# Pre-attention layernorm: per-batch normalisation moved from VectorE to ScalarE through a precomputed shift, with related start-up and wait edits

A Trainium2 kernel in raw Bass, reviewed for correctness before it was run.

## The reference

~~~python
import numpy as np
import jax
import jax.numpy as jnp
def _softmax(x, axis=-1):
    return jax.nn.softmax(x, axis=axis)
def _gelu(x):
    return jax.nn.gelu(x, approximate=True)
def _silu(x):
    return jax.nn.silu(x)
def _sigmoid(x):
    return jax.nn.sigmoid(x)
def _layernorm(x, axis=-1, eps=1e-05):
    m = jnp.mean(x, axis=axis, keepdims=True)
    v = jnp.var(x, axis=axis, keepdims=True)
    return (x - m) / jnp.sqrt(v + eps)
def _scatter_add(tgt, idx, src, axis=0):
    return tgt.at[idx].add(src)
def _segment_sum(src, seg, n):
    return jax.ops.segment_sum(src, seg, n)
kernel_name = 'mk_seq_preln_d1_jaxref_r8_4eab13'
def setup_inputs(seed: int=0):
    np.random.seed(seed)
    _w = jnp.asarray
    def _L0_attn_setup():
        import jax, jax.numpy as jnp
        import numpy as np
        EMBED_DIM = 128
        BLOCK_SIZE = 256
        key = jax.random.key(seed)
        kx, kk, kq, kv = jax.random.split(key, 4)
        s = 1.0 / np.sqrt(EMBED_DIM)
        x = jax.random.normal(kx, (4, BLOCK_SIZE, EMBED_DIM), dtype=jnp.float32)
        Wk = jax.random.uniform(kk, (EMBED_DIM, EMBED_DIM), jnp.float32, -s, s)
        Wq = jax.random.uniform(kq, (EMBED_DIM, EMBED_DIM), jnp.float32, -s, s)
        Wv = jax.random.uniform(kv, (EMBED_DIM, EMBED_DIM), jnp.float32, -s, s)
        return {'x': x, 'Wk': Wk, 'Wq': Wq, 'Wv': Wv}
    _L0_attn_in = _L0_attn_setup()
    def _L0_ffn_setup():
        import jax, jax.numpy as jnp
        import numpy as np
        B, S, DIM = (2, 256, 128)
        HID = 256
        E, NSH, TOPK = (8, 2, 2)
        def _ffn(x, w1, w2, w3):
            return jax.nn.silu(x @ w1.T) * (x @ w3.T) @ w2.T
        key = jax.random.key(seed)
        ks = jax.random.split(key, 8)
        sc = 0.02
        return {'x': jax.random.normal(ks[0], (B, S, DIM), jnp.float32), 'router_w': jax.random.normal(ks[1], (E, DIM), jnp.float32) * sc, 'expert_bias': jnp.zeros((E,), jnp.float32), 'w1': jax.random.normal(ks[2], (E, HID, DIM), jnp.float32) * sc, 'w3': jax.random.normal(ks[3], (E, HID, DIM), jnp.float32) * sc, 'w2': jax.random.normal(ks[4], (E, DIM, HID), jnp.float32) * sc, 'sw1': jax.random.normal(ks[5], (NSH, HID, DIM), jnp.float32) * sc, 'sw3': jax.random.normal(ks[6], (NSH, HID, DIM), jnp.float32) * sc, 'sw2': jax.random.normal(ks[7], (NSH, DIM, HID), jnp.float32) * sc}
    _L0_ffn_in = _L0_ffn_setup()
    _d = {'L0_attn_x': _L0_attn_in['x'], 'L0_attn_Wk': _L0_attn_in['Wk'], 'L0_attn_Wq': _L0_attn_in['Wq'], 'L0_attn_Wv': _L0_attn_in['Wv'], 'L0_ffn_router_w': _L0_ffn_in['router_w'], 'L0_ffn_expert_bias': _L0_ffn_in['expert_bias'], 'L0_ffn_w1': _L0_ffn_in['w1'], 'L0_ffn_w3': _L0_ffn_in['w3'], 'L0_ffn_w2': _L0_ffn_in['w2'], 'L0_ffn_sw1': _L0_ffn_in['sw1'], 'L0_ffn_sw3': _L0_ffn_in['sw3'], 'L0_ffn_sw2': _L0_ffn_in['sw2']}
    _x0 = _d['L0_attn_x']
    _d['L0_attn_x'] = jax.random.normal(jax.random.fold_in(jax.random.key(seed), 1), (4, 1024, 128), dtype=_x0.dtype)
    del _x0
    return _d
def reference(L0_attn_x, L0_attn_Wk, L0_attn_Wq, L0_attn_Wv, L0_ffn_router_w, L0_ffn_expert_bias, L0_ffn_w1, L0_ffn_w3, L0_ffn_w2, L0_ffn_sw1, L0_ffn_sw3, L0_ffn_sw2):
    def _L0_attn_ref(x, Wk, Wq, Wv):
        import jax, jax.numpy as jnp
        import numpy as np
        EMBED_DIM = 128
        BLOCK_SIZE = 256
        B, T, C = x.shape
        K = jnp.einsum('btc,kc->btk', x, Wk)
        Q = jnp.einsum('btc,kc->btk', x, Wq)
        V = jnp.einsum('btc,kc->btk', x, Wv)
        scores = jnp.einsum('bqc,bkc->bqk', Q, K) / jnp.sqrt(jnp.float32(C))
        causal = jnp.tril(jnp.ones((T, T), dtype=bool))
        scores = jnp.where(causal, scores, -jnp.inf)
        weights = jax.nn.softmax(scores, axis=-1)
        out = jnp.einsum('bqk,bkc->bqc', weights, V)
        return out
    def _L0_ffn_ref(x, router_w, expert_bias, w1, w3, w2, sw1, sw3, sw2):
        import jax, jax.numpy as jnp
        import numpy as np
        B, S, DIM = (2, 256, 128)
        HID = 256
        E, NSH, TOPK = (8, 2, 2)
        def _ffn(x, w1, w2, w3):
            return jax.nn.silu(x @ w1.T) * (x @ w3.T) @ w2.T
        bs, sl, d = x.shape
        xf = x.reshape(-1, d)
        shared = jnp.zeros_like(xf)
        for i in range(sw1.shape[0]):
            shared = shared + _ffn(xf, sw1[i], sw2[i], sw3[i])
        logits = xf @ router_w.T + expert_bias
        rw, sel = jax.lax.top_k(logits, TOPK)
        rw = jax.nn.softmax(rw.astype(jnp.float32), axis=-1).astype(x.dtype)
        onehot = jax.nn.one_hot(sel, E, dtype=x.dtype)
        combine = jnp.einsum('tk,tke->te', rw, onehot)
        def body(acc, ew):
            e1, e3, e2, cw = ew
            acc = acc + cw[:, None] * _ffn(xf, e1, e2, e3)
            return (acc, None)
        out, _ = jax.lax.scan(body, jnp.zeros_like(xf), (w1, w3, w2, combine.T))
        out = out + shared
        return out.reshape(bs, sl, -1)
    x = L0_attn_x
    x = x + _L0_attn_ref(_layernorm(x, axis=-1), L0_attn_Wk, L0_attn_Wq, L0_attn_Wv)
    x = x + _L0_ffn_ref(_layernorm(x, axis=-1), L0_ffn_router_w, L0_ffn_expert_bias, L0_ffn_w1, L0_ffn_w3, L0_ffn_w2, L0_ffn_sw1, L0_ffn_sw3, L0_ffn_sw2)
    return x
_drawn_inputs = setup_inputs
def setup_inputs(seed=0):
    import zlib
    import numpy as np
    out = dict(_drawn_inputs(seed))
    spreads = {'L0_ffn_expert_bias': (0.0, 0.8)}
    factors = {'L0_ffn_router_w': 8.0,
     'L0_ffn_w1': 8.0,
     'L0_ffn_w3': 8.0,
     'L0_ffn_w2': 8.0,
     'L0_ffn_sw1': 4.847,
     'L0_ffn_sw3': 4.826,
     'L0_ffn_sw2': 4.836}
    for name, (base, spread) in spreads.items():
        noise = np.random.default_rng([zlib.crc32(name.encode()), seed]).standard_normal(out[name].shape)
        drawn = base * np.exp(spread * noise) if base else spread * noise
        out[name] = jnp.asarray(drawn.astype(out[name].dtype))
    for name, factor in factors.items():
        out[name] = (out[name] * factor).astype(out[name].dtype)
    return out
~~~

## The kernel before

This version passed the check below.

Parts that the change does not touch are left out, as marked.

~~~python
from contextlib import ExitStack
import concourse.bass as bass
from concourse import mybir
F32 = mybir.dt.float32
F32R = mybir.dt.float32r
BF16 = mybir.dt.bfloat16
I32 = mybir.dt.int32
U32 = mybir.dt.uint32
ALU = mybir.AluOpType
ACT = mybir.ActivationFunctionType
AXX = mybir.AxisListType.X
P = 128
CREDIT = 3
EPS = 1e-5
MASKED = -3.0e38
def done(n):
    return n + 1 + CREDIT
class Chain:
    def __init__(self, eng, sem, per):
        self.eng, self.sem, self.per = eng, sem, per
    def start(self, n):
        self.base, self.k = CREDIT + n * self.per, 0
# ... lines 23 to 33 left out
def build(nc, x, wk, wq, wv, router_w, expert_bias, w1, w3, w2, sw1, sw3, sw2, out, xbuf, ybuf):
    B, T, C = x.shape
    E, HID, _ = w1.shape
    NSH = sw1.shape[0]
    NX = NSH + E
    NTOK = B * T
    NT = NTOK // P
    TB = T // P
    KTOP = 2
    REGION = NTOK + P
    ROW = C + 2
    SLOTS = 4 * -(-((KTOP * NTOK + E * (P - 1)) // P) // 4)
    PAIRS = SLOTS // 2
    SPARE = SLOTS - KTOP * NTOK // P
    GT = 4
    NG = NT // GT
    WCOLS = 2 * HID + HID // P * C
    WBLK = WCOLS // P
    SCALE = float(C) ** -0.5
# ... lines 53 to 55 left out
    with ExitStack() as ctx:
        def sb(name, shape, dt=F32):
            return ctx.enter_context(nc.sbuf_tensor(name, shape, dt))
        def sem(name):
            return ctx.enter_context(nc.semaphore(name))
# ... lines 61 to 63 left out
        raw = [sb(f"raw{n}", [P, WBLK, P]) for n in range(2)]
        wqkv = sb("wqkv", [P, 3, C])
        rw_raw = sb("rw_raw", [P, C])
        bias_col = sb("bias_col", [E, 1])
        SM = 3 * C
        sm_hi = sb("sm_hi", [P, SM], F32R)
        sm_lo = sb("sm_lo", [P, SM], F32R)
        ident = sb("ident", [P, P])
        ident_b = sb("ident_b", [P, P], BF16)
        ones_b = sb("ones_b", [P, P], BF16)
        upper_b = sb("upper_b", [P, P], BF16)
        mask_b = sb("mask_b", [P, P], BF16)
        mhalf = sb("mhalf", [P, TB])
        iota_e = sb("iota_e", [P, E])
        region0 = sb("region0", [P, E])
        padrow = sb("padrow", [P, ROW])
        row_id = sb("row_id", [P, KTOP, NT], I32)
        stats = sb("stats", [P, TB, 6])
        mv = sb("mv", [P, TB, 2])
        veps = sb("veps", [P, TB])
        rstd = sb("rstd", [P, TB])
        xn = sb("xn", [P, TB, C])
        xT_hi = sb("xT_hi", [P, T], F32R)
        xT_lo = sb("xT_lo", [P, T], F32R)
        yT_hi = sb("yT_hi", [P, T], F32R)
        yT_lo = sb("yT_lo", [P, T], F32R)
        v_hi = sb("v_hi", [P, T], F32R)
        v_lo = sb("v_lo", [P, T], F32R)
        prob = [sb(f"prob{n}", [P, T]) for n in range(2)]
        pT_hi = [sb(f"pT_hi{n}", [P, T], F32R) for n in range(2)]
        pT_lo = [sb(f"pT_lo{n}", [P, T], F32R) for n in range(2)]
        nmax = sb("nmax", [P, TB])
        rsum = sb("rsum", [P, TB])
        rinv = sb("rinv", [P, TB])
        stats2 = sb("stats2", [P, TB, 6])
        mv2 = sb("mv2", [P, TB, 2])
        veps2_p = sb("veps2_p", [P, TB + NT])
        veps2 = veps2_p[:, TB:]
        mean2_p = sb("mean2_p", [P, TB + NT])
        mean2 = mean2_p[:, TB:]
        rstd2_p = sb("rstd2_p", [P, TB + NT])
        rstd2 = rstd2_p[:, TB:]
        shift2 = sb("shift2", [P, NT])
# ... lines 107 to 150 left out
        NC = 8
        CT = NT // NC
        RING = 4
# ... lines 154 to 157 left out
        ps = ctx.enter_context(nc.psum_tensor("ps", [P, 8 * 512], F32))
        def bank(n, cols=512, first=0):
            return ps[:, n * 512 + first:n * 512 + first + cols]
        def tile_of(a, t):
            return a[:, bass.ds(t, 1), :].rearrange("p o c -> p (o c)")
        WHALF = WCOLS // 2
        def w_halves(a, b, j):
            return a[:, bass.ds(NSH + 2 * b + j // 2, 1), j % 2 * WHALF:(j % 2 + 1) * WHALF].rearrange("p o c -> p (o c)")
        ORDER = [n // 2 if n % 2 == 0 else TB - 1 - n // 2 for n in range(TB)]
# ... lines 167 to 169 left out
                return [(1, 0, i + 1)]
            return [(4, 0, 4), (5, 4, i + 1)]
        FILL_BANK = (7, 1, 7, 1, 4, 5)
        CH = [sum(len(chunks(m)) for m in range(k)) for k in range(TB)]
        NCH = CH[-1] + len(chunks(TB - 1))
        def halves(a, k):
            return a.rearrange("p (s h) -> p s h", s=2)[:, :, k * HID:(k + 1) * HID]
        def alone(eng):
            eng.sem_inc(S["passed"], 1)
        s_x0 = sem("s_x0")
        s_x1 = sem("s_x1")
        s_small = sem("s_small")
        s_raw = [sem(f"s_raw{n}") for n in range(2)]
        s_pad0 = sem("s_pad0")
        s_rows = [sem(f"s_rows{n}") for n in range(2)]
        s_padw = sem("s_padw")
        s_xg = [sem(f"s_xg{n}") for n in range(4)]
        s_yw = [sem(f"s_yw{n}") for n in range(4)]
        s_yb = [sem(f"s_yb{n}") for n in range(NC)]
        s_out = [sem(f"s_out{n}") for n in range(2)]
        names = ("c_fin row1 wfT wfhi wflo c_const c_norm2 c_yid c_st1 rinv c_st2 c_agg c_rt1 c_rt2 c_tab c_tab2 tabr c_cnt c_n2 zeroed zero2 padpos pow1 pow2 passed const wT whi wlo smT smhi smlo st1 norm1 score nmax prob pT pThi pTlo pv x2 "
                 "fill fhi flo st2 norm2 shift2 t2 t2hi t2lo lt lthi r3 rt1 rk rt2 tanh rows_sent "
                 "gu silu mul hhi hlo yT yThi back addb tab tx xhi xlo emeta eh esilu emul eth ehhi ehlo ey eyout "
                 "ysent yall fin0 fin").split()
        S = {n: sem("s_" + n) for n in names}
        block = ctx.enter_context(nc.Block())
        def credit(eng, *which):
            for n in which:
                eng.sem_inc(S[n], CREDIT)
        @block.sync
        def _(sp):
            sp.dma_start(x_all[:, 0:TB, :], x_rows[:, 0:TB, :]).then_inc(s_x0, 16)
            for n, w in enumerate((wq, wk, wv)):
                sp.dma_start(wqkv[:, n, :], w).then_inc(s_small, 16)
            sp.wait_ge(S["zeroed"], 1)
            sp.dma_start(rw_raw[0:E, :], router_w).then_inc(s_small, 16)
            sp.dma_start(bias_col[:], expert_bias.rearrange("(e o) -> e o", o=1)).then_inc(s_small, 16)
            def load_expert(par, a1, a3, a2):
                sp.dma_start(raw[par][:, 0:2, :], a1.rearrange("o (j p) c -> p (o j) c", p=P)).then_inc(s_raw[par], 16)
                sp.dma_start(raw[par][:, 2:4, :], a3.rearrange("o (j p) c -> p (o j) c", p=P)).then_inc(s_raw[par], 16)
                sp.dma_start(raw[par][:, 4:6, :].rearrange("p j c -> p (j c)"),
                             a2.rearrange("o p h -> p (o h)")).then_inc(s_raw[par], 16)
            for n in range(NSH):
                load_expert(n, sw1[n:n + 1], sw3[n:n + 1], sw2[n:n + 1])
            sp.dma_start(x_all[:, TB:NT, :], x_rows[:, TB:NT, :]).then_inc(s_x1, 16)
            with sp.Fori(0, B) as b:
                for k in range(2):
# ... lines 217 to 234 left out
            for q in range(4):
                sp.dma_start(xg[:, q, :], xbuf[bass.ds(first[q], P), :]).then_inc(s_xg[q], 16)
            def load_slots(i, off):
                p, par = 2 * i + off, off % 2
# ... lines 239 to 257 left out
        def _(pl):
# ... lines 259 to 280 left out
            def rstd_1():
                pl.tensor_tensor(rstd[:], veps[:], mhalf[:], ALU.pow).then_inc(S["pow1"], 1)
            def rstd_2(b):
                pl.wait_ge(S["st2"], done(b))
                alone(pl)
                bt = bass.ds(b * TB, TB)
                pl.tensor_tensor(rstd2_p[:, bt], veps2_p[:, bt], mhalf[:], ALU.pow).then_inc(S["pow2"], 1)
            pl.wait_ge(S["st1"], done(0))
            rstd_1()
            with pl.Fori(0, B - 1) as b:
                rstd_2(b)
                pl.wait_ge(S["st1"], done(b + 1))
                rstd_1()
            rstd_2(B - 1)
# ... lines 295 to 302 left out
            def send(i, off):
                g, par = 2 * i + off, off % 2
                pl.wait_ge(S["row1"], done(KTOP * g + 1))
                pl.wait_ge(S["rt2"], done(g))
                alone(pl)
                for t in range(GT):
# ... lines 309 to 337 left out
                    pl.indirect_dma_start(out=ybuf, out_offset=bass.IndirectOffsetOnAxis(ap=yid[q][:], axis=0),
                                          in_=yrow[q][:], in_offset=None, bounds_check=KTOP * NTOK - 1,
                                          oob_is_err=False).then_inc(s_yw[q], 16)
            def sent_y(i, off):
                for k in range(2):
                    pl.wait_ge(s_yw[2 * (off % 2) + k], (i + off // 2 + 1) * 16)
                pl.nop().then_inc(S["ysent"], 1)
            send_y(0, 0)
            with pl.Fori(0, PAIRS // 2 - 1) as i:
                send_y(i, 1)
                sent_y(i, 0)
                send_y(i, 2)
                sent_y(i, 1)
            send_y(PAIRS // 2 - 1, 1)
            sent_y(PAIRS // 2 - 1, 0)
            sent_y(PAIRS // 2 - 1, 1)
            pl.nop().then_inc(S["yall"], 1)
        @block.scalar
        def _(act):
            credit(act, "c_n2", "norm2", "row1", "wfhi", "whi", "smhi", "prob", "pThi", "fhi", "t2hi", "lthi", "tanh", "silu", "hhi", "yThi",
                   "xhi", "esilu", "ehhi")
            for n, factor in enumerate((1.0, SCALE, 1.0)):
                act.wait_ge(S["smT"], done(0))
                act.activation(sm_hi[:, n * C:(n + 1) * C], bank(7, C, n * C), ACT.Copy, scale=factor).then_inc(S["smhi"], 1)
            for n in range(NSH):
                act.wait_ge(S["wT"], done(n))
                act.activation(w_hi[:, n, :], bank(2 + 2 * n, WCOLS), ACT.Copy).then_inc(S["whi"], 1)
            def wf_hi(b, j):
                act.wait_ge(S["wfT"], done(4 * b + j))
                alone(act)
                act.activation(w_halves(w_hi, b, j), bank(7, WHALF), ACT.Copy).then_inc(S["wfhi"], 1)
            def fill_hi(b, f):
                act.wait_ge(S["fill"], done(6 * b + f))
                dst = (xT_hi, yT_hi, v_hi)[f // 2]
                if f < 4:
                    act.wait_ge(S["score"], done(TB * b - 1))
                else:
                    act.wait_ge(S["pv"], done(TB * b - 1))
                act.activation(dst[:, f % 2 * 512:f % 2 * 512 + 512], bank(FILL_BANK[f]), ACT.Copy).then_inc(S["fhi"], 1)
            def exp(b, k):
                i, n = ORDER[k], TB * b + k
                act.wait_ge(S["nmax"], done(n))
                act.wait_ge(S["pT"], done(NCH * b + (CH[k - 1] if k else 0) - 1))
                act.wait_ge(S["rinv"], done(n - 2))
                act.activation(prob[k % 2][:, 0:(i + 1) * P], bank(2 * (k % 2), (i + 1) * P), ACT.Exp,
                               bias=nmax[:, i:i + 1], accum_out=rsum[:, i:i + 1]).then_inc(S["prob"], 1)
            def pT_split(b, k, h):
                bk, j0, j1 = chunks(k)[h]
# ... lines 386 to 388 left out
            c_n2 = Chain(act, S["c_n2"], GT)
            def normalise2(i, off, first=0, last=GT):
                g, par = 2 * i + off, off % 2
                if first == 0:
# ... lines 393 to 397 left out
                if last == GT:
                    c_n2.end()
                    act.nop().then_inc(S["norm2"], 1)
            def t2_hi(i, off, bk=6):
                g = 2 * i + off
                act.wait_ge(S["t2"], done(g))
                act.activation(x2T_hi[off % 2][:], bank(bk), ACT.Copy).then_inc(S["t2hi"], 1)
            def first_exps(b):
                exp(b, 0)
                fill_hi(b, 4)
                exp(b, 1)
                fill_hi(b, 5)
            def batch_act(b, more):
                pT_split(b, 0, 0)
                wf_hi(b, 0)
                for k in range(2, TB):
                    for h in range(len(chunks(k - 1))):
                        pT_split(b, k - 1, h)
                    if k == 3:
                        wf_hi(b, k - 1)
                    exp(b, k)
                    if k == 2 or k == 4:
                        wf_hi(b, k - 1)
                    if not more and k == 5:
                        act.wait_ge(S["shift2"], 1)
                        normalise2(0, 0)
                    if not more and k == 6:
                        normalise2(0, 1)
                if more:
                    fill_hi(b + 1, 0)
                else:
                    t2_hi(0, 0, 7)
                pT_split(b, TB - 1, 0)
                if more:
                    fill_hi(b + 1, 1)
                pT_split(b, TB - 1, 1)
                if more:
                    fill_hi(b + 1, 2)
                    fill_hi(b + 1, 3)
                    first_exps(b + 1)
            for f in range(4):
                fill_hi(0, f)
            first_exps(0)
            with act.Fori(0, B - 1) as b:
                batch_act(b, True)
            batch_act(B - 1, False)
            def rows(i, off):
                g, par = 2 * i + off, off % 2
                act.wait_ge(S["rows_sent"], done(g - 2))
                alone(act)
                for k in range(KTOP):
                    act.activation(xrow[k][par][:, :, 0:C], xn[:, par * GT:(par + 1) * GT, :], ACT.Copy).then_inc(S["row1"], 1)
            def lt_bias(i, off, bk=6):
                g = 2 * i + off
                act.wait_ge(S["lt"], done(g))
                act.wait_ge(S["r3"], done(g - 1))
                act.activation(logitT[:], bank(bk)[0:E, :], ACT.Identity, bias=bias_col[:]).then_inc(S["lthi"], 1)
            def unit_silu(g, u):
                n = 4 * g + u
# ... lines 457 to 464 left out
            def weights(g):
                act.wait_ge(S["rt1"], done(g))
                act.activation(gapt[:], gap[:], ACT.Tanh, scale=0.5).then_inc(S["tanh"], 1)
            def shared_copy(i, off):
                g = 2 * i + off
# ... lines 470 to 503 left out
            unit_hi(0, 1)
            act.wait_ge(S["shift2"], 2)
            with act.Fori(0, NG // 2 - 1) as i:
                shared_act(i, 0, True, True)
# ... lines 508 to 529 left out
                    x_hi(i, off + 2)
                if h:
                    e_silu(i, off + 1)
                h_hi(i, off)
            x_hi(0, 0)
            x_hi(0, 1)
            e_silu(0, 0)
            e_step(0, 0)
            with act.Fori(0, PAIRS // 2 - 2) as i:
                e_step(i, 1)
                e_step(i, 2)
            L = PAIRS // 2 - 1
            e_step(L - 1, 1)
            e_step(L, 0, x=False)
            e_step(L, 1, x=False, h=False)
            for n in range(NC):
                act.wait_ge(S["fin"], done(n))
                t = slice(n * CT, (n + 1) * CT)
                act.dma_start(out_rows[:, t, :], x_all[:, t, :]).then_inc(s_out[n % 2], 16)
        @block.vector
        def _(ve):
            credit(ve, "norm1", "c_st1", "rinv", "c_st2", "c_agg", "c_rt1", "c_rt2", "c_tab", "c_tab2", "c_cnt", "c_fin", "wflo", "wlo", "smlo", "st1", "nmax", "pTlo", "x2", "flo", "st2", "t2lo", "rt1", "rt2",
                   "mul", "hlo", "addb", "xlo", "emeta", "emul", "ehlo", "eyout", "fin")
            c1 = Chain(ve, S["c_st1"], 2 * TB)
            def stats1(b, first, last):
                if first == 0:
                    c1.start(b)
                for t in range(first, last):
                    c1.inc(ve.bn_stats(stats[:, t, :], tile_of(x_all, b * TB + t)))
            def aggr1(b):
                c1.wait()
                alone(ve)
                for t in range(TB):
                    c1.inc(ve.bn_aggr(mv[:, t, :], stats[:, t, :]))
                c1.end()
                ve.tensor_scalar(veps[:], mv[:, :, 1], EPS, None, ALU.add).then_inc(S["st1"], 1)
            def normalise(b, first, last):
                if first == 0:
                    ve.wait_ge(S["pow1"], done(b))
                    ve.wait_ge(S["fill"], done(6 * b - 2))
                for t in range(first, last):
                    ve.tensor_scalar(xn[:, t, :], tile_of(x_all, b * TB + t), mv[:, t, 0:1], rstd[:, t:t + 1],
                                     ALU.subtract, ALU.mult).then_inc(S["norm1"], 1)
            ve.memset(stats2[:], 1.0).then_inc(S["zero2"], 1)
            ve.wait_ge(s_x0, 16)
            stats1(0, 0, TB)
            aggr1(0)
            ve.wait_ge(S["smhi"], done(2))
            for n, factor in enumerate((1.0, SCALE, 1.0)):
                c = slice(n * C, (n + 1) * C)
                ve.scalar_tensor_tensor(out=sm_lo[:, c], in0=bank(7, C, n * C), scalar=factor, in1=sm_hi[:, c].bitcast(F32),
                                        op0=ALU.mult, op1=ALU.subtract).then_inc(S["smlo"], 1)
            normalise(0, 0, TB)
            def shared_lo(n):
                ve.wait_ge(S["whi"], done(n))
                ve.tensor_tensor(w_lo[:, n, :], bank(2 + 2 * n, WCOLS), w_hi[:, n, :].bitcast(F32), ALU.subtract).then_inc(S["wlo"], 1)
            def wf_lo(b, j):
                ve.wait_ge(S["wfhi"], done(4 * b + j))
                ve.tensor_tensor(w_halves(w_lo, b, j), bank(7, WHALF), w_halves(w_hi, b, j).bitcast(F32),
                                 ALU.subtract).then_inc(S["wflo"], 1)
            def fill_lo(b, f):
                src_hi = (xT_hi, yT_hi, v_hi)[f // 2]
                dst = (xT_lo, yT_lo, v_lo)[f // 2]
                ve.wait_ge(S["fhi"], done(6 * b + f))
                c = slice(f % 2 * 512, f % 2 * 512 + 512)
                ve.tensor_tensor(dst[:, c], bank(FILL_BANK[f]), src_hi[:, c].bitcast(F32), ALU.subtract).then_inc(S["flo"], 1)
            def invert(b, k):
                i = ORDER[k]
                ve.reciprocal(rinv[:, i:i + 1], rsum[:, i:i + 1]).then_inc(S["rinv"], 1)
            def row_max(b, k):
                i, n = ORDER[k], TB * b + k
                ve.wait_ge(S["score"], done(n))
                ve.wait_ge(S["prob"], done(n - 2))
                ve.tensor_reduce(nmax[:, i:i + 1], bank(2 * (k % 2), (i + 1) * P), AXX, ALU.max,
                                 negate=True).then_inc(S["nmax"], 1)
            def pT_rest(b, k, h):
                bk, j0, j1 = chunks(k)[h]
                ve.wait_ge(S["pThi"], done(NCH * b + CH[k] + h))
                ve.tensor_tensor(pT_lo[k % 2][:, j0 * P:j1 * P], bank(bk, (j1 - j0) * P),
                                 pT_hi[k % 2][:, j0 * P:j1 * P].bitcast(F32), ALU.subtract).then_inc(S["pTlo"], 1)
            def add_attn(b, k):
                i, n = ORDER[k], TB * b + k
                ve.wait_ge(S["pv"], done(n))
                ve.wait_ge(S["rinv"], done(n))
                xt = tile_of(x_all, TB * b + i)
                ve.scalar_tensor_tensor(out=xt, in0=bank(6, P), scalar=rinv[:, i:i + 1], in1=xt,
                                        op0=ALU.mult, op1=ALU.add).then_inc(S["x2"], 1)
            c_x2 = Chain(ve, S["c_st2"], TB)
            c_agg = Chain(ve, S["c_agg"], TB)
            def stats_2(b, k):
                ve.wait_ge(S["x2"], done(TB * b + k))
                alone(ve)
                c_x2.inc(ve.bn_stats(stats2[:, ORDER[k], :], tile_of(x_all, TB * b + ORDER[k])))
            def aggr_2(b):
                c_agg.start(b)
                ve.wait_ge(S["st2"], done(b - 1))
                alone(ve)
                for t in range(TB):
# ... lines 628 to 630 left out
                ve.tensor_copy(mean2_p[:, bt], mv2[:, :, 0])
                ve.tensor_scalar(veps2_p[:, bt], mv2[:, :, 1], EPS, None, ALU.add).then_inc(S["st2"], 1)
            def shift_2(first, last):
                ve.wait_ge(S["pow2"], done(last // TB))
                t = slice(first, last)
                ve.scalar_tensor_tensor(out=shift2[:, t], in0=mean2[:, t], scalar=-1.0, in1=rstd2[:, t], op0=ALU.mult,
                                        op1=ALU.mult).then_inc(S["shift2"], 1)
            def t2_lo(i, off, bk=6):
                g = 2 * i + off
                ve.wait_ge(S["t2hi"], done(g))
                ve.tensor_tensor(x2T_lo[off % 2][:], bank(bk), x2T_hi[off % 2][:].bitcast(F32),
                                 ALU.subtract).then_inc(S["t2lo"], 1)
            def batch_dve(b, more):
                c_x2.start(b)
                for k in range(1, TB):
                    if k >= 2:
                        row_max(b, k)
                    for h in range(len(chunks(k - 1))):
                        pT_rest(b, k - 1, h)
                    invert(b, k - 1)
                    if k >= 2:
                        add_attn(b, k - 2)
                    if k <= 4:
                        wf_lo(b, k - 1)
                    if k >= 3:
                        stats_2(b, k - 3)
                    if k == 2:
                        c_x2.wait()
                        aggr_2(b)
                    if more and k <= 3:
                        stats1(b + 1, 3 * (k - 1), min(3 * k, TB))
                    if more and k == 4:
                        aggr1(b + 1)
                    if more and 5 <= k <= 7:
                        normalise(b + 1, 3 * (k - 5), min(3 * (k - 4), TB))
                    if not more and k == 3:
                        shift_2(0, (B - 1) * TB)
                if more:
                    fill_lo(b + 1, 0)
                else:
                    t2_lo(0, 0, 7)
                pT_rest(b, TB - 1, 0)
                if more:
                    fill_lo(b + 1, 1)
                pT_rest(b, TB - 1, 1)
                invert(b, TB - 1)
                add_attn(b, TB - 2)
                if more:
                    fill_lo(b + 1, 2)
                    fill_lo(b + 1, 3)
                    row_max(b + 1, 0)
                if not more:
                    return
                add_attn(b, TB - 1)
                for k in range(TB - 3, TB):
                    stats_2(b, k)
# ... lines 687 to 700 left out
            ve.wait_ge(s_x1, 16)
            ve.wait_ge(S["zero2"], 1)
            with ve.Fori(0, B - 1) as b:
                batch_dve(b, True)
# ... lines 705 to 707 left out
            def route1(i, off):
                g = 2 * i + off
                c_rt1.start(g)
                ve.wait_ge(S["r3"], done(g))
                alone(ve)
                for t in range(GT):
                    c_rt1.inc(ve.max(top[:, t, :], bank(7, E, t * E)))
                c_rt1.wait()
                alone(ve)
                for t in range(GT):
                    c_rt1.inc(ve.max_index(topi[:, t, :], top[:, t, :], bank(7, E, t * E)))
                c_rt1.wait()
                c_rt1.link(ve.tensor_copy(topf[:], topi[:, :, 0:KTOP].rearrange("p t k -> p k t")))
                c_rt1.inc(ve.tensor_tensor(hot[:], iota_e[:].unsqueeze(1).unsqueeze(1).broadcast_to([P, KTOP, GT, E]),
                                           topf[:].unsqueeze(3).broadcast_to([P, KTOP, GT, E]), ALU.is_equal))
                c_rt1.inc(ve.tensor_tensor(gap[:], top[:, :, 0], top[:, :, 1], ALU.subtract))
                c_rt1.end()
                ve.tensor_tensor(hot_b[:], hot[:, 0], hot[:, 1], ALU.add).then_inc(S["rt1"], 1)
            def route2(i, off):
                g, par = 2 * i + off, off % 2
                c_rt2.start(g)
                ve.wait_ge(S["rk"], done(g))
                ve.wait_ge(S["tanh"], done(g))
                ve.wait_ge(S["rows_sent"], done(g - 2))
                c_rt2.inc(ve.tensor_tensor(place[:], bank(7, GT * E, 64).rearrange("p (t e) -> p t e", e=E),
                                           count[:].unsqueeze(1).broadcast_to([P, GT, E]), ALU.add))
# ... lines 734 to 740 left out
                c_rt2.end()
                ve.nop().then_inc(S["rt2"], 1)
            def unit_mul(g, u):
                n = 4 * g + u
                ve.wait_ge(S["silu"], done(n))
                ve.wait_ge(S["hhi"], done(n - 2))
                ve.tensor_tensor(hid[u % 2][:], sil[u % 2][:], bank(2 * (u % 2) + 1), ALU.mult).then_inc(S["mul"], 1)
            def unit_lo(g, u):
                ve.wait_ge(S["hhi"], done(4 * g + u))
                ve.tensor_tensor(hT_lo[u % 2][:], hid[u % 2][:], hT_hi[u % 2][:].bitcast(F32),
                                 ALU.subtract).then_inc(S["hlo"], 1)
            c_tab = Chain(ve, S["c_tab"], 10)
            def expert_ends():
# ... lines 754 to 762 left out
            def ended():
                c_tab.wait()
                c_tab.inc(ve.tensor_tensor(past[:], iota_s[:].unsqueeze(2).broadcast_to([1, SLOTS, E]),
                                           t8[2][:].unsqueeze(1).broadcast_to([1, SLOTS, E]), ALU.is_ge))
            def slot_rows():
# ... lines 768 to 771 left out
                ve.scalar_tensor_tensor(out=slot_ri[:], in0=iota_s[:], scalar=float(P), in1=slot_t[:],
                                        op0=ALU.mult, op1=ALU.add).then_inc(S["tabr"], 1)
            def step_tables():
                c = Chain(ve, S["c_tab2"], 7)
# ... lines 776 to 880 left out
            L = PAIRS // 2 - 1
# ... lines 882 to 893 left out
        def _(pe):
# ... lines 895 to 937 left out
            def score(b, k):
                i, n = ORDER[k], TB * b + k
                pe.wait_ge(S["prob"], done(n - 2))
                if k < 2:
                    pe.wait_ge(S["flo"], done(6 * b + 2 + k))
                q = slice(i * P, (i + 1) * P)
                width = (i + 1) * P
# ... lines 945 to 950 left out
            def p_transpose(b, k, h):
# ... lines 952 to 954 left out
                if k == 1:
                    pe.wait_ge(S["flo"], done(6 * b + 4 + h))
                pe.wait_ge(S["pTlo"], done(NCH * b + CH[k] + h - 3))
                for j in range(j0, j1):
                    last = pe.transpose(bank(bk, P, (j - j0) * P), prob[k % 2][:, j * P:(j + 1) * P], ident[:])
                last.then_inc(S["pT"], 1)
            def pv(b, k, h):
                bk, j0, j1 = chunks(k)[h]
                i = ORDER[k]
                pe.wait_ge(S["pTlo"], done(NCH * b + CH[k] + h))
                if h == 0:
                    pe.wait_ge(S["x2"], done(TB * b + k - 1))
                for j in range(j0, j1):
                    c = slice(j * P, (j + 1) * P)
                    last = product(bank(6, P), pT_hi[k % 2][:, c], pT_lo[k % 2][:, c], v_hi[:, c], v_lo[:, c],
                                   start=j == 0, stop=j == i)
                if j1 == i + 1:
                    last.then_inc(S["pv"], 1)
            def t2(i, off, bk=6):
                g, par = 2 * i + off, off % 2
                pe.wait_ge(S["norm2"], done(g))
                pe.wait_ge(S["lthi"], done(g - 1))
                for t in range(GT):
                    last = pe.transpose(bank(bk, P, t * P), xn[:, par * GT + t, :], ident[:])
                last.then_inc(S["t2"], 1)
            def logits_T(i, off, bk=6):
                g = 2 * i + off
                pe.wait_ge(S["t2lo"], done(g))
                product(bank(bk), r_hi, r_lo, x2T_hi[off % 2][:], x2T_lo[off % 2][:]).then_inc(S["lt"], 1)
            def batch_pe(b, more):
                for k in range(TB):
                    score(b, k)
# ... lines 987 to 989 left out
                    if k == TB - 1:
                        pe.wait_ge(S["wflo"], done(4 * b + 3))
                        if more:
                            fill(b + 1, 0)
# ... lines 994 to 1004 left out
                if more:
                    pe.wait_ge(S["pTlo"], done(NCH * b + CH[TB - 2]))
                    fill(b + 1, 1)
                p_transpose(b, TB - 1, 1)
# ... lines 1009 to 1012 left out
                else:
                    pe.wait_ge(S["pTlo"], done(NCH * b + CH[TB - 2]))
                    logits_T(0, 0, 1)
                pv(b, TB - 1, 0)
                pv(b, TB - 1, 1)
            pe.wait_ge(S["smlo"], done(2))
            for f in range(4):
                fill(0, f)
            pe.wait_ge(S["wlo"], done(NSH - 1))
            with pe.Fori(0, B - 1) as b:
                batch_pe(b, True)
            batch_pe(B - 1, False)
            def logits(i, off):
                g = 2 * i + off
                pe.wait_ge(S["lthi"], done(g))
                pe.wait_ge(S["rt2"], done(g - 1))
                alone(pe)
                for t in range(GT):
                    last = pe.transpose(bank(7, E, t * E), logitT[:, t * P:(t + 1) * P], ident[0:E, 0:E])
                last.then_inc(S["r3"], 1)
            def ranks(i, off):
                g = 2 * i + off
                pe.wait_ge(S["rt1"], done(g))
                pe.wait_ge(S["rt2"], done(g - 1))
                hot2 = hot_b[:].rearrange("p t e -> p (t e)")
                pe.matmul(bank(7, GT * E, 64), upper_b[:], hot2, start=True, stop=False)
                for t in range(GT - 1):
                    pe.matmul(bank(7, (GT - 1 - t) * E, 64 + (t + 1) * E).rearrange("p (t e) -> p t e", e=E), ones_b[:],
                              hot_b[:, t:t + 1, :].broadcast_to([P, GT - 1 - t, E]), start=False, stop=t == GT - 2)
                pe.matmul(bank(7, GT * E, 128), ones_b[:], hot2, start=True, stop=True).then_inc(S["rk"], 1)
            def unit_up(i, off, u):
                g = 2 * i + off
# ... lines 1045 to 1063 left out
                for t in range(GT):
                    last = pe.transpose(bank(5, P, t * P), shT[:, t * P:(t + 1) * P], ident[:])
                last.then_inc(S["back"], 1)
            def shared_pe(i, off, route):
                unit_up(i, off, 2)
                unit_down(i, off, 0)
                if route:
                    t2(i, off + 1)
                unit_up(i, off, 3)
                unit_down(i, off, 1)
                if route:
                    logits_T(i, off + 1)
                    unit_up(i, off + 1, 0)
                    logits(i, off + 1)
                unit_down(i, off, 2)
                unit_down(i, off, 3)
                if route:
                    unit_up(i, off + 1, 1)
                    ranks(i, off + 1)
                shared_back(i, off)
            logits(0, 0)
            pe.wait_ge(S["x2"], done(NT - 1))
            unit_up(0, 0, 0)
            unit_up(0, 0, 1)
            ranks(0, 0)
            with pe.Fori(0, NG // 2 - 1) as i:
                shared_pe(i, 0, True)
                shared_pe(i, 1, True)
            shared_pe(NG // 2 - 1, 0, True)
            shared_pe(NG // 2 - 1, 1, False)
            def step_experts(n):
                v = pe.value_load(step_wi[0:1, n])
                return [[bass.ds(nc.s_assert_within(pe.snap((v >> (8 * m + 4 * k)) & 15), NSH, NX - 1,
                                                    skip_runtime_bounds_check_because="slot_tables keeps them in range"), 1)
                         for k in range(2)] for m in range(2)]
            def x_transpose(i, off):
                p, par = 2 * i + off, off % 2
                for k in range(2):
                    pe.wait_ge(s_xg[2 * par + k], (i + off // 2 + 1) * 16)
                pe.wait_ge(S["xlo"], done(p - 1))
                for k in range(2):
                    last = pe.transpose(bank(4, P, k * P), xg[:, 2 * par + k, 0:C], ident[:])
                last.then_inc(S["tx"], 1)
            def up(i, off, which):
                p, par = 2 * i + off, off % 2
                pe.wait_ge(S["xlo"], done(p))
# ... lines 1110 to 1154 left out
            L = PAIRS // 2 - 1
# ... lines 1156 to 1162 left out
INPUTS = ["L0_attn_x", "L0_attn_Wk", "L0_attn_Wq", "L0_attn_Wv", "L0_ffn_router_w", "L0_ffn_expert_bias",
          "L0_ffn_w1", "L0_ffn_w3", "L0_ffn_w2", "L0_ffn_sw1", "L0_ffn_sw3", "L0_ffn_sw2"]
def kernel(**inputs):
# ... lines 1166 to 1170 left out
    for name in INPUTS:
        a = np.ascontiguousarray(inputs[name])
        arrays[name] = a
        args.append(nc.dram_tensor(name, a.shape, mybir.dt.from_np(a.dtype), kind="ExternalInput").ap())
    shape = arrays["L0_attn_x"].shape
    tokens, experts = shape[0] * shape[1], arrays["L0_ffn_w1"].shape[0]
    out = nc.dram_tensor("out", shape, F32, kind="ExternalOutput").ap()
    xbuf = nc.dram_tensor("xbuf", (experts * (tokens + P) + 8 * P, shape[2] + 2), F32).ap()
    ybuf = nc.dram_tensor("ybuf", (2 * tokens, shape[2]), F32).ap()
# ... lines 1180 to 1183 left out
~~~

## The change

The change takes the eight per-tile normalise instructions of batches 1 to 3 off the busy vector engine. VectorE now computes one `shift = -mean * rstd` per batch, and ScalarE applies `x * rstd + shift` as an Identity activation with per-partition scale and bias, at k = 5 and 6 of the attention loop. Batch 0 is still normalised on VectorE during start-up. The vector engine's start-up is shortened, and TensorE's wait on the last attention residual moves behind the first two shared-expert up-projections so that they can start earlier.

~~~diff
--- before.py
+++ after.py
@@ -81,8 +81,9 @@
         stats = sb("stats", [P, TB, 6])
         mv = sb("mv", [P, TB, 2])
         veps = sb("veps", [P, TB])
         rstd = sb("rstd", [P, TB])
+        shift = sb("shift", [P, TB])
         xn = sb("xn", [P, TB, C])
         xT_hi = sb("xT_hi", [P, T], F32R)
         xT_lo = sb("xT_lo", [P, T], F32R)
         yT_hi = sb("yT_hi", [P, T], F32R)
@@ -187,9 +188,9 @@
         s_yw = [sem(f"s_yw{n}") for n in range(4)]
         s_yb = [sem(f"s_yb{n}") for n in range(NC)]
         s_out = [sem(f"s_out{n}") for n in range(2)]
         names = ("c_fin row1 wfT wfhi wflo c_const c_norm2 c_yid c_st1 rinv c_st2 c_agg c_rt1 c_rt2 c_tab c_tab2 tabr c_cnt c_n2 zeroed zero2 padpos pow1 pow2 passed const wT whi wlo smT smhi smlo st1 norm1 score nmax prob pT pThi pTlo pv x2 "
-                 "fill fhi flo st2 norm2 shift2 t2 t2hi t2lo lt lthi r3 rt1 rk rt2 tanh rows_sent "
+                 "fill fhi flo st2 norm2 shift1 shift2 t2 t2hi t2lo lt lthi r3 rt1 rk rt2 tanh rows_sent "
                  "gu silu mul hhi hlo yT yThi back addb tab tx xhi xlo emeta eh esilu emul eth ehhi ehlo ey eyout "
                  "ysent yall fin0 fin").split()
         S = {n: sem("s_" + n) for n in names}
         block = ctx.enter_context(nc.Block())
@@ -355,8 +356,16 @@
         @block.scalar
         def _(act):
             credit(act, "c_n2", "norm2", "row1", "wfhi", "whi", "smhi", "prob", "pThi", "fhi", "t2hi", "lthi", "tanh", "silu", "hhi", "yThi",
                    "xhi", "esilu", "ehhi")
+            def normalise(b, first, last):
+                if first == 0:
+                    act.wait_ge(S["shift1"], done(b - 1))
+                    act.wait_ge(S["fill"], done(6 * b - 3))
+                    alone(act)
+                for t in range(first, last):
+                    act.activation(xn[:, t, :], tile_of(x_all, b * TB + t), ACT.Identity,
+                                   bias=shift[:, t:t + 1], scale=rstd[:, t:t + 1]).then_inc(S["norm1"], 1)
             for n, factor in enumerate((1.0, SCALE, 1.0)):
                 act.wait_ge(S["smT"], done(0))
                 act.activation(sm_hi[:, n * C:(n + 1) * C], bank(7, C, n * C), ACT.Copy, scale=factor).then_inc(S["smhi"], 1)
             for n in range(NSH):
@@ -417,8 +426,10 @@
                         wf_hi(b, k - 1)
                     exp(b, k)
                     if k == 2 or k == 4:
                         wf_hi(b, k - 1)
+                    if more and 5 <= k <= 6:
+                        normalise(b + 1, 4 * (k - 5), 4 * (k - 4))
                     if not more and k == 5:
                         act.wait_ge(S["shift2"], 1)
                         normalise2(0, 0)
                     if not more and k == 6:
@@ -547,9 +558,9 @@
                 t = slice(n * CT, (n + 1) * CT)
                 act.dma_start(out_rows[:, t, :], x_all[:, t, :]).then_inc(s_out[n % 2], 16)
         @block.vector
         def _(ve):
-            credit(ve, "norm1", "c_st1", "rinv", "c_st2", "c_agg", "c_rt1", "c_rt2", "c_tab", "c_tab2", "c_cnt", "c_fin", "wflo", "wlo", "smlo", "st1", "nmax", "pTlo", "x2", "flo", "st2", "t2lo", "rt1", "rt2",
+            credit(ve, "norm1", "shift1", "c_st1", "rinv", "c_st2", "c_agg", "c_rt1", "c_rt2", "c_tab", "c_tab2", "c_cnt", "c_fin", "wflo", "wlo", "smlo", "st1", "nmax", "pTlo", "x2", "flo", "st2", "t2lo", "rt1", "rt2",
                    "mul", "hlo", "addb", "xlo", "emeta", "emul", "ehlo", "eyout", "fin")
             c1 = Chain(ve, S["c_st1"], 2 * TB)
             def stats1(b, first, last):
                 if first == 0:
@@ -562,25 +573,24 @@
                 for t in range(TB):
                     c1.inc(ve.bn_aggr(mv[:, t, :], stats[:, t, :]))
                 c1.end()
                 ve.tensor_scalar(veps[:], mv[:, :, 1], EPS, None, ALU.add).then_inc(S["st1"], 1)
-            def normalise(b, first, last):
-                if first == 0:
-                    ve.wait_ge(S["pow1"], done(b))
-                    ve.wait_ge(S["fill"], done(6 * b - 2))
-                for t in range(first, last):
-                    ve.tensor_scalar(xn[:, t, :], tile_of(x_all, b * TB + t), mv[:, t, 0:1], rstd[:, t:t + 1],
-                                     ALU.subtract, ALU.mult).then_inc(S["norm1"], 1)
-            ve.memset(stats2[:], 1.0).then_inc(S["zero2"], 1)
+            def shift_1(b):
+                ve.wait_ge(S["pow1"], done(b))
+                ve.scalar_tensor_tensor(out=shift[:], in0=mv[:, :, 0], scalar=-1.0, in1=rstd[:], op0=ALU.mult,
+                                        op1=ALU.mult).then_inc(S["shift1"], 1)
             ve.wait_ge(s_x0, 16)
             stats1(0, 0, TB)
             aggr1(0)
             ve.wait_ge(S["smhi"], done(2))
             for n, factor in enumerate((1.0, SCALE, 1.0)):
                 c = slice(n * C, (n + 1) * C)
                 ve.scalar_tensor_tensor(out=sm_lo[:, c], in0=bank(7, C, n * C), scalar=factor, in1=sm_hi[:, c].bitcast(F32),
                                         op0=ALU.mult, op1=ALU.subtract).then_inc(S["smlo"], 1)
-            normalise(0, 0, TB)
+            ve.wait_ge(S["pow1"], done(0))
+            for t in range(TB):
+                ve.tensor_scalar(xn[:, t, :], x_all[:, t, :], mv[:, t, 0:1], rstd[:, t:t + 1],
+                                 ALU.subtract, ALU.mult).then_inc(S["norm1"], 1)
             def shared_lo(n):
                 ve.wait_ge(S["whi"], done(n))
                 ve.tensor_tensor(w_lo[:, n, :], bank(2 + 2 * n, WCOLS), w_hi[:, n, :].bitcast(F32), ALU.subtract).then_inc(S["wlo"], 1)
             def wf_lo(b, j):
@@ -660,10 +670,10 @@
                     if more and k <= 3:
                         stats1(b + 1, 3 * (k - 1), min(3 * k, TB))
                     if more and k == 4:
                         aggr1(b + 1)
-                    if more and 5 <= k <= 7:
-                        normalise(b + 1, 3 * (k - 5), min(3 * (k - 4), TB))
+                    if more and k == 5:
+                        shift_1(b + 1)
                     if not more and k == 3:
                         shift_2(0, (B - 1) * TB)
                 if more:
                     fill_lo(b + 1, 0)
@@ -1081,11 +1091,11 @@
                     unit_up(i, off + 1, 1)
                     ranks(i, off + 1)
                 shared_back(i, off)
             logits(0, 0)
-            pe.wait_ge(S["x2"], done(NT - 1))
             unit_up(0, 0, 0)
             unit_up(0, 0, 1)
+            pe.wait_ge(S["x2"], done(NT - 1))
             ranks(0, 0)
             with pe.Fori(0, NG // 2 - 1) as i:
                 shared_pe(i, 0, True)
                 shared_pe(i, 1, True)
~~~

## The check

The check is the build for the chip, then a run in the instruction-level simulator with its race detector on. The run must end, and the outputs must be finite and agree with the reference within bounds. The ways it can end:

A. it passes
B. a data race: two accesses to the same memory (SBUF, PSUM or DRAM) that nothing orders, a PSUM bank conflict among them
C. a semaphore race: a wait that different increments can meet, or an increment or clear that is not ordered with a wait and can change what the wait sees
D. deadlock or hang: instructions wait on each other for ever, whether the build finds the cycle, the simulator stops, or the run times out
E. NaN or inf turns up in an output or on the way
F. wrong values: finite, but they differ from the reference by more than the check allows
G. a read of memory that was never written or still holds another tile's data, or an access out of bounds
H. the build refuses the kernel: no space, an operand or instruction that the hardware rules do not allow, or a check of the builder such as low-precision accumulation
I. the chip stops the program with an error

## The review, before the run

Sizes: B = 4, T = 1024, TB = 8, NT = 32. Each credited semaphore starts at 3, and `done(n)` is n + 4.

**`shift1` counts.** VectorE credits 3. `shift_1(b + 1)` increments once per trip of the three-trip loop. ScalarE's `normalise(b + 1, ...)` waits `done(b)`, which is 4 on the first trip, and the first increment makes 4. This matches.

**`norm1` producers.** VectorE gives 3 + 8 for batch 0, and ScalarE gives 8 per later batch. ScalarE's first increment follows `shift1`, which VectorE issues after its own eight. The two producers are ordered.

**`xn` reuse.** ScalarE waits `fill` at `done(6 * b - 3)`, which covers fills 0 to 3 of the previous batch. ScalarE has also already waited for fills 4 and 5 in `fill_hi`. Safe.

**`rstd`, `shift`, `mv` reuse.** The next `aggr1` comes at k = 4 of the following batch. By then VectorE has consumed `fhi` and `prob` results that ScalarE issued after its normalise. Safe.

**Numerics and form.** `x * rstd - mean * rstd` is the same layernorm. Identity with an `[E, 1]` bias is already used in `lt_bias`, and ACTIVATE takes per-partition scale and bias. The new tile is 32 bytes per partition, and one more semaphore is small.

**PE wait on `x2`.** `done(NT - 1)` now follows two `unit_up` calls. These use banks 0 to 3, while `add_attn` reads bank 6. The wait still precedes `ranks`. This looks harmless, though the body of `unit_up` is only partly shown.

**`zero2` and `stats2`.** This place deserves the least trust. The diff deletes `ve.memset(stats2[:], 1.0).then_inc(S["zero2"], 1)` along with the old `normalise`. No added line replaces it.

The semaphore stays in `names`, and `ve.wait_ge(S["zero2"], 1)` still stands just before VectorE's `with ve.Fori(0, B - 1) as b:`. `zero2` is not in the vector or scalar credit list.

An increment in the omitted Pool lines is unlikely. The deleted memset's own increment was enough for the wait for 1, and the earlier version passed. So `zero2` stays 0, and the wait for 1 is never met.

What follows with numbers:
- VectorE finishes the batch 0 normalise and its start-up work, then stops at `zero2 >= 1`. `batch_dve(0, True)` never starts.
- `pT_rest(0, 0, 0)` never runs, so `pTlo` stays at 3. PE's `pv(0, 0, 0)` needs `done(0)` = 4.
- `row_max(0, 2)` never runs. ScalarE's `exp(0, 2)` needs `nmax` at `done(2)` = 6 and gets at most the credit plus the two start-up maxima.
- `aggr_2(0)` never increments `st2`, so Pool's `rstd_2(0)` waits for 4 with only 3.

All four compute engines end up blocked, and no DMA or engine can raise `zero2`. The Trainium skill's page on debugging hangs lists an unsatisfiable set of semaphore waits among the causes of a kernel-level hang, and this is one.

The memset also had a data purpose. `aggr_2(b)` at k = 2 aggregates the previous batch's statistics, so on trip 0 it reads `stats2` before any complete set has been written. Its result goes to the pad columns of `mean2_p` and `veps2_p`. Deleting only the wait would therefore turn the hang into a read of unwritten memory on that first trip. The fix is to restore the memset with its increment.

The hang comes before that read and before any ScalarE normalise, so it is the first failure. The start-up work that VectorE completes before the wait is ordered as in the earlier version. For batch 0 only the `fill` wait was dropped, and credit already met it.

Chances: A 2%, B 1%, C 1%, D 92%, E 1%, F 0.5%, G 2%, H 0.5%, I 0%.

Forecast: D.

## The result

The version deadlocked.

~~~text
DeadlockException: Deadlock detected!
simulate(): machine quiescent with 11 timeline(s) still parked — deadlock:
  core 0 I-1772: parked on SemWait { wait: SyncWait { sync_type: semaphore, id: 147, ant_name: Some("s_zero2"), wait_mode: sem_ge_imm, wait_value: Some(1), wait_reg: None }, receive_overhead_ns: 11 }
  core 0 I-3086: parked on DeviceAcquire { device: Engine { engine: PE, component: WAIT_STAGE }, role: OTHER, parts: DeviceParts { mask: 65535, mode: 0 } }
  core 0 I-3086: parked on SemWait { wait: SyncWait { sync_type: semaphore, id: 131, ant_name: Some("s_wflo"), wait_mode: sem_ge_reg, wait_value: None, wait_reg: Some("PE_tmp_3083") }, receive_overhead_ns: 29 }
  core 0 I-3087: parked on DeviceAcquire { device: Engine { engine: PE, component: WAIT_STAGE }, role: OTHER, parts: DeviceParts { mask: 65535, mode: 0 } }
  core 0 I-3088: parked on DeviceAcquire { device: Engine { engine: PE, component: WAIT_STAGE }, role: OTHER, parts: DeviceParts { mask: 65535, mode: 0 } }
  core 0 I-3090: parked on DeviceAcquire { device: Engine { engine: PE, component: WAIT_STAGE }, role: OTHER, parts: DeviceParts { mask: 65535, mode: 0 } }
  core 0 I-457: parked on SemWait { wait: SyncWait { sync_type: semaphore, id: 172, ant_name: Some("s_st2"), wait_mode: sem_ge_reg, wait_value: None, wait_reg: Some("Pool_tmp_454") }, receive_overhead_ns: 8 }
  core 0 I-4701: parked on SemWait { wait: SyncWait { sync_type: semaphore, id: 129, ant_name: Some("s_wfT"), wait_mode: sem_ge_reg, wait_value: None, wait_reg: Some("SP_tmp_74") }, receive_overhead_ns: 0 }
  core 0 I-896: parked on SemWait { wait: SyncWait { sync_type: semaphore, id: 162, ant_name: Some("s_nmax"), wait_mode: sem_ge_reg, wait_value: None, wait_reg: Some("Activation_tmp_893") }, receive_overhead_ns: 4 }
  The program has branches, so an instruction said to be still to come may never run.
  Core 0: DVE is stuck at I-1772 (RegisterMove, just before kernel.py:618): s_zero2 (Sem147) is 0 and must be >= 1. Nothing found on this core adds to it.
  Core 0: ACT is stuck at I-896 (EventSemaphore, just before kernel.py:391): s_nmax (Sem162) is 5 and must be >= 6. DVE I-1838 (TensorReduce, kernel.py:613) would add 1, but comes 16 instructions after I-1772, where DVE is stuck; 13 more instructions would add to it.
  Core 0: PL is stuck at I-457 (EventSemaphore, just before kernel.py:288): s_st2 (Sem172) is 3 and must be >= 4. DVE I-1894 (TensorScalarPtr, kernel.py:642) would add 1, but comes 43 instructions after I-1772, where DVE is stuck; 2 more instructions would add to it.
[cut]
~~~

## The repair

A later version passed the same check. Against the failing version:

~~~diff
--- before.py
+++ after.py
@@ -568,18 +568,19 @@
                 for t in range(first, last):
                     c1.inc(ve.bn_stats(stats[:, t, :], tile_of(x_all, b * TB + t)))
             def aggr1(b):
                 c1.wait()
                 alone(ve)
                 for t in range(TB):
                     c1.inc(ve.bn_aggr(mv[:, t, :], stats[:, t, :]))
                 c1.end()
                 ve.tensor_scalar(veps[:], mv[:, :, 1], EPS, None, ALU.add).then_inc(S["st1"], 1)
+            ve.memset(stats2[:], 1.0).then_inc(S["zero2"], 1)
             def shift_1(b):
                 ve.wait_ge(S["pow1"], done(b))
                 ve.scalar_tensor_tensor(out=shift[:], in0=mv[:, :, 0], scalar=-1.0, in1=rstd[:], op0=ALU.mult,
                                         op1=ALU.mult).then_inc(S["shift1"], 1)
             ve.wait_ge(s_x0, 16)
             stats1(0, 0, TB)
             aggr1(0)
             ve.wait_ge(S["smhi"], done(2))
             for n, factor in enumerate((1.0, SCALE, 1.0)):
~~~

## Why

The fault is one deletion. The change removes the vector engine's old `normalise`, and the next line goes with it: `ve.memset(stats2[:], 1.0).then_inc(S["zero2"], 1)`. No added line replaces it. That memset carried the only increment of `zero2`: the tool reports "Nothing found on this core adds to it."

In VectorE's code order, the start-up work for batch 0 comes first. Then come `ve.wait_ge(s_x1, 16)`, `ve.wait_ge(S["zero2"], 1)` and the loop `with ve.Fori(0, B - 1) as b:` with `batch_dve`. `zero2` is not in the vector or scalar credit list and is 0 in the report. VectorE therefore parks with "s_zero2 (Sem147) is 0 and must be >= 1", and the tool finds nothing on this core that adds to it.

Three of the other engines wait directly for work that stands after that point in VectorE's code; SP's link to it is not shown:

- **ScalarE.** In `batch_act`, `exp(0, 2)` waits for `nmax` at `done(2)` = 6. The credit of 3 plus two start-up maxima gives 5. The third would come from `row_max(0, 2)` inside `batch_dve`. The tool says the same: 5 against 6, with the TensorReduce "16 instructions after I-1772, where DVE is stuck".
- **Pool.** `rstd_2(0)` waits for `st2` at `done(0)` = 4. The credit gives 3. The fourth comes from the last line of `aggr_2(0)`, also inside `batch_dve`, "43 instructions after I-1772".
- **TensorE.** It is parked on `s_wflo`, which `wf_lo` increments inside `batch_dve`. The report does not print the value it needs.
- **SP.** It is parked on `s_wfT`. SP's wait on it and the lines that add to it are left out, so its place in the chain follows from the semaphore's name only.

This is no circular wait. One wait has no producer, and the other engines starve behind it.

The repair is a single line, and every line of it bears on the fault. It puts the memset with its increment back, after `aggr1` and before `shift_1`. `zero2` then reaches 1 and the loop can start.

It is a cure and does not merely silence the check, because the memset also supplies data. At k = 2, `batch_dve` calls `aggr_2(b)`, which aggregates the previous batch's statistics. On trip 0 no `stats_2` call in the code shown has yet run. The result goes to the pad columns on that trip, since `mean2` begins at column `TB` of `mean2_p`, and `bt`, if `aggr_2` defines it as `rstd_2` does (its own line is left out), begins at column 0. Deleting the wait instead would leave that first aggregation reading unwritten memory (not run).

The later version keeps everything else in the change and passes: ScalarE's `normalise`, `shift_1` and its semaphore, and TensorE's later wait on `x2`. Those parts are not to blame.

The evidence does not settle which left-out TensorE line holds the `wflo` wait.

## On a chip

By the code, a chip would hang too: nothing raises `zero2`, so VectorE would wait at that line for ever and the execute would time out. The Trainium skill's "Debugging Trainium Hangs" names unsatisfiable semaphore waits as a cause of kernel hangs; no chip run is shown.

## The review in hindsight

The forecast and the cause were right. The deciding step was to treat the deletion as two things: "The diff deletes `ve.memset(stats2[:], 1.0).then_inc(S["zero2"], 1)` along with the old `normalise`. No added line replaces it." The review then found the surviving `ve.wait_ge(S["zero2"], 1)` and checked the visible credit lists. It argued against a hidden increment in the left-out Pool lines, and the tool found no increment on this core. Its arithmetic for ScalarE (`nmax` at 5, needs 6) and Pool (`st2` at 3, needs 4) matches the report exactly.

One detail was incomplete. For TensorE the review named the wait of `pv(0, 0, 0)` on `pTlo`, which indeed could not be met, but the tool shows TensorE parked on `s_wflo`. Both semaphores are raised inside `batch_dve`, so the conclusion is unaffected. The TensorE lines around that wait are left out, so the exact stopping place could not be read from the code.

## What to carry to other kernels

When a change moves or deletes a helper, read every removed line that is not part of it, and list the semaphore each one increments. For each such semaphore, search for the remaining waits and for a remaining producer; a name still in the table and a wait still in the code prove nothing about an increment. Before dropping an orphaned wait instead, find what data the deleted instruction wrote and who reads it first.
